# A change to a kernel

A Trainium2 kernel in raw Bass. Each change is traced through the code before it is run; then its result is given, and at the end why.

## The inputs

From the reference program:

~~~python
kernel_name = 'mk_perceiver_d2_seqx_r4_5ff850'
~~~

The reference program's inputs, by name, type and shape:

~~~text
x: float32 [64, 32, 256]
ctx_1024: float32 [64, 257, 256]
mask_BxSxS2_ik1: int32 [64, 32, 257]
L0_xattn_wq: float32 [256, 256]
L0_xattn_wk: float32 [256, 256]
L0_xattn_wv: float32 [256, 256]
L0_xattn_w_out: float32 [256, 256]
L0_attn_W1: float32 [256, 1536]
L0_attn_b1: float32 [1536]
L0_attn_W2: float32 [512, 256]
L0_attn_b2: float32 [256]
L0_attn_init_h: float32 [512]
L0_ffn_Wg: float32 [256, 8]
L0_ffn_W1: float32 [8, 256, 1024]
L0_ffn_b1: float32 [8, 1024]
L0_ffn_W2: float32 [8, 1024, 256]
L0_ffn_b2: float32 [8, 256]
L0_ffn_Ws1: float32 [256, 1024]
L0_ffn_bs1: float32 [1024]
L0_ffn_Ws2: float32 [1024, 256]
L0_ffn_bs2: float32 [256]
L1_xattn_wq: float32 [256, 256]
L1_xattn_bq: float32 [256]
L1_xattn_wk: float32 [256, 256]
L1_xattn_bk: float32 [256]
L1_xattn_wv: float32 [256, 256]
L1_xattn_bv: float32 [256]
L1_attn_Wq: float32 [256, 256]
L1_attn_bq: float32 [256]
L1_attn_Wk: float32 [256, 256]
L1_attn_bk: float32 [256]
L1_attn_Wv: float32 [256, 256]
L1_attn_bv: float32 [256]
L1_ffn_gate_w: float32 [16, 256]
L1_ffn_gate_bias: float32 [16]
L1_ffn_w1: float32 [16, 192, 256]
L1_ffn_w2: float32 [16, 256, 192]
L1_ffn_w3: float32 [16, 192, 256]
L1_ffn_ws1: float32 [192, 256]
L1_ffn_ws2: float32 [256, 192]
L1_ffn_ws3: float32 [192, 256]
~~~

## The kernel

This version passes the check below. Parts that the changes do not touch are left out, as marked.

~~~python
from contextlib import ExitStack
import numpy as np
import concourse.bass as bass
from concourse import mybir
F32 = mybir.dt.float32
BF16 = mybir.dt.bfloat16
F16 = mybir.dt.float16
I32 = mybir.dt.int32
U32 = mybir.dt.uint32
ALU = mybir.AluOpType
ACT = mybir.ActivationFunctionType
AX = mybir.AxisListType
P = 128
B, S, D = 64, 32, 256
SK = 257
T = B * S
# ... lines 17 to 19 left out
NT = T // P
# ... lines 21 to 25 left out
E1, I1, K1 = 16, 192, 4
# ... lines 27 to 33 left out
class Count:
    def __init__(self, sem, credit=0, unit=1):
        self.sem, self.credit, self.unit, self.base = sem, credit, unit, 0
    def at(self, n):
        return (n + self.credit + self.base) * self.unit
    def next(self):
        self.base += 1
        return self.at(0)
class Core:
    def __init__(self, nc, ctx, dram):
        self.nc, self.ctx, self.dram = nc, ctx, dram
        self.counts = []
    def sb(self, name, shape, dt=F32, ctx=None):
        if ctx is not None:
            name = f"{self.stage}_{name}"
        return (ctx or self.ctx).enter_context(self.nc.sbuf_tensor(name, shape, dt))
    def count(self, name, credit=0, unit=1):
        self.counts.append(Count(self.ctx.enter_context(self.nc.semaphore(name)), credit, unit))
        return self.counts[-1]
def group(g):
# ... lines 54 to 60 stand in the diff
    g = np.arange(16)[None, :]
    parts = {
        "ident": p == c,
        "pair": p // HD % 2 == np.arange(2 * S)[None, :] // S,
        "repeat": p % S == np.arange(2 * S)[None, :] % S,
        "causal": np.where((p // S == c // S) & (c <= p), 0.0, MASKED),
# ... lines 67 to 73 stand in the diff
def start(k):
    nc, d = k.nc, k.dram
    with nc.Block() as block:
        @block.sync
        def _(sp):
            for g in range(G):
                sp.dma_start(k.x[:, tiles_of(g), :], d["x"][g * TG:(g + 1) * TG, :].rearrange("(t p) d -> p t d", p=P)).then_inc(k.x_loaded[g].sem, 16)
        @block.scalar
        def _(act):
            act.dma_start(k.consts[:, :], d["consts"]).then_inc(k.consts_loaded.sem, 16)
        @block.gpsimd
        def _(pool):
            for s in k.counts:
                if s.credit:
                    pool.sem_inc(s.sem, s.credit * s.unit)
        @block.vector
        def _(dve):
            dve.memset(k.ones_row[:, :], 1.0)
            dve.memset(k.ones_h[:, :], 1.0)
            dve.memset(k.eps[:, :], EPS / NS ** 2)
# ... lines 94 to 104 left out
        self.fetch, self.prepare, self.rows, self.units = fetch, prepare, rows, units
def boundary(k, b):
    nc, ps = k.nc, k.ps
    H = NT // 2
    PB, TB = 0, 2
    k.entered += 1
    e = k.entered
    with ExitStack() as ctx, nc.Block() as block:
# ... lines 113 to 117 left out
        raw = [k.sb(f"raw_{n}", [P, k.dram[n].shape[0] // P, k.dram[n].shape[1]], ctx=ctx) for n in b.split]
# ... lines 119 to 129 left out
        def _(sp):
            for n, t in zip(b.split, raw):
                sp.dma_start(t[:, :, :], k.dram[n].rearrange("(c p) n -> p c n", p=P)).then_inc(k.split_loaded.sem, 16)
            for n in b.plain:
                sp.dma_start(k.w[n][:, :, :], k.dram[n].rearrange("(c p) n -> p c n", p=P)).then_inc(k.plain_loaded.sem, 16)
            if b.fetch:
                b.fetch(sp)
            if b.rows:
                for t in range(NT):
                    sp.wait_ge(k.l_low.sem, k.l_low.at(t + 1))
                    sp.dma_start(k.n_rows[t * P:(t + 1) * P, :], row[t % 4][:, :, :].rearrange("p x d -> p (x d)")).then_inc(k.l_rows[t % 4].sem, 16)
                for q in range(4):
                    sp.wait_ge(k.l_rows[q].sem, k.l_rows[q].at(NT // 4))
            sp.wait_ge(k.plain_loaded.sem, k.plain_loaded.at(len(b.plain)))
# ... lines 144 to 180 left out
                act.activation(k.ident_h[:, :], k.c["ident"], ACT.Copy).then_inc(k.ident_ready.sem, 1)
# ... lines 182 to 278 left out
    k.first = False
# ... lines 280 to 285 left out
        last = pe.matmul(k.ps[:, 4 + u % 4, :], w[:, c, m * P:(m + 1) * P], x[:, c, group(g)], start=(n == 0), stop=(n == len(products) - 1))
# ... lines 287 to 304 left out
def heads_attention(k, stage):
    nc, ps, c_ = k.nc, k.ps, k.c
# ... lines 307 to 327 left out
    with ExitStack() as ctx:
# ... lines 329 to 343 left out
        KB, VB, TB, OB, SB = 0, 1, 2, 3, 4
        wk, wv = k.w["L0_xattn_wk_t"], k.w["L0_xattn_wv_t"]
        pair = c_["pair"]
        def after(i, p, n):
            return i + (p + n) // 2, (p + n) % 2
        with nc.Block() as block:
            @block.sync
            def _(sp):
                def fetch(i, p):
                    b = 2 * i + p
                    sp.wait_ge(k.a_centred.sem, k.a_centred.at(b - 1))
                    sp.dma_start(ctx_t[p][:, :, :], k.dram["ctx_t"][bass.ds(b, 1), :, :].rearrange("o (c p) n -> p (o c) n", p=P)).then_inc(k.a_ctx[p].sem, 16)
                    sp.wait_ge(k.a_maskb.sem, k.a_maskb.at(b - 1))
                    for r in range(4):
                        sp.dma_start(mask_i[p][r * S:(r + 1) * S, :], k.dram["mask"][bass.ds(b, 1), :, :].rearrange("o s n -> (o s) n")).then_inc(k.a_mask[p].sem, 16)
                with sp.Fori(0, B // 2) as i:
                    fetch(i, 0)
                    fetch(i, 1)
            @block.tensor
            def _(pe):
# ... lines 364 to 385 left out
                def scores(i, p):
# ... lines 387 to 389 left out
                    for c in range(C):
                        for r in range(4):
                            rows = slice(r * S, (r + 1) * S)
# ... lines 393 to 395 left out
                    for c in range(C):
                        for r in range(4):
                            rows = slice(r * S, (r + 1) * S)
# ... lines 399 to 588 left out
    nc, ps = k.nc, k.ps
    N = 2
# ... lines 591 to 635 left out
            def _(act):
                act.activation(g_init[:, 0, :], init[:, 0, :], ACT.Sigmoid).then_inc(k.r_init.sem, 1)
                act.wait_ge(k.r_init.sem, 2)
                for u in range(G * J):
                    j, p = u % J, u % N
                    act.wait_ge(k.r_proj.sem, k.r_proj.at(u + 1))
                    if u >= N:
                        act.wait_ge(k.r_scan.sem, k.r_scan.at(u - N + 1))
                    for part in (1, 2, 0):
                        act.activation(sig[p][:, part, :], ps[:, 3 * (u % 2) + part, :], ACT.Sigmoid, scale=1 / (WS * NS), bias=bias1[:, 0, part * J + j:part * J + j + 1])
                    act.activation(val[p][:, :], ps[:, 3 * (u % 2), :], ACT.Identity, scale=1 / (WS * NS), bias=bias_half[:, j:j + 1]).then_inc(k.r_sig.sem, 1)
# ... lines 647 to 692 left out
            def _(pool):
                for t in range(NT):
                    pool.tensor_tensor(k.x[:, t, :], k.x[:, t, :], bias2[:, 0, :], ALU.add).then_inc(k.r_biased.sem, 1)
def top8(k, dve, values, v8, i8, i8f):
    for t in range(NT):
        last = dve.max(v8[:, t, :], values[:, t, :])
# ... lines 699 to 701 left out
        last = dve.max_index(i8[:, t, :], v8[:, t, :], values[:, t, :])
# ... lines 703 to 706 left out
class Mixture:
    def __init__(self, n, experts, chosen, blocks, width, shared_weight):
        self.n, self.E, self.K, self.blocks, self.width, self.shared_weight = n, experts, chosen, blocks, width, shared_weight
        self.tiles = T * chosen // P + experts - 1
# ... lines 711 to 725 stand in the diff
    E, K, NTL = mix.E, mix.K, mix.tiles
    LB, PB, SB = 7, 6, 5
    with ExitStack() as ctx, nc.Block() as block:
        hot = k.sb("hot", [P, K, E, NT], ctx=ctx)
# ... lines 730 to 735 left out
        need_i = k.sb("need_i", [P, E], I32, ctx=ctx)
        need = k.sb("need", [P, E], ctx=ctx)
        ones_e = k.sb("ones_e", [P, E], ctx=ctx)
# ... lines 739 to 744 stand in the diff
        hi_f = k.sb("hi_f", [P, K, NT], ctx=ctx)
# ... lines 746 to 753 stand in the diff
        def _(pe):
            for t in range(NT):
                products = [(w, x, c) for w, x in three(wg, (k.n_h, k.n_l)) for c in range(C)]
                for n, (w, x, c) in enumerate(products):
                    last = pe.matmul(ps[:, LB, t * E:(t + 1) * E], x[:, c, t * P:(t + 1) * P], w[:, c, :], start=(n == 0), stop=(n == len(products) - 1))
            last.then_inc(k.m_logits.sem, 1)
# ... lines 760 to 775 stand in the diff
        @block.sync
        def _(sp):
            first = mix.E * mix.blocks
            for q in range(mix.blocks):
                sp.wait_ge(k.t_wlow.sem, k.t_wlow.at(max(q - 1, 0)))
                sp.dma_start(raw[q % 2][:, :], k.dram[f"m{mix.n}_w"][first + q, :, :]).then_inc(k.t_raw[q % 2].sem, 16)
        @block.gpsimd
        def _(pool):
            first = mix.E * mix.blocks
            for q in range(mix.blocks):
                pool.wait_ge(k.t_raw[q % 2].sem, k.t_raw[q % 2].at(q // 2 + 1))
                pool.tensor_scalar(wh[:, first + q, :], raw[q % 2][:, :], WS, 1.0, ALU.mult, ALU.mult)
                pool.tensor_scalar(raw[q % 2][:, :], raw[q % 2][:, :], WS, 1.0, ALU.mult, ALU.mult).then_inc(k.t_cast.sem, 1)
                pool.wait_ge(k.t_cast.sem, k.t_cast.at(q + 1))
                pool.tensor_tensor(wl[:, first + q, :], raw[q % 2][:, :], wh[:, first + q, :], ALU.subtract).then_inc(k.t_wlow.sem, 1)
        @block.vector
        def _(dve):
# ... lines 793 to 796 left out
            dve.tensor_copy(iota_h[:, :], c_["iota"])
            choose(dve)
            iota = c_["iota"][:, 0:E].unsqueeze(2).broadcast_to([P, E, NT])
# ... lines 800 to 805 left out
            for kk in range(2, K):
                dve.tensor_tensor(tmp[:, :, :], tmp[:, :, :], hot[:, kk, :, :], ALU.add).then_inc(k.m_chain.sem, 1)
# ... lines 808 to 815 left out
            dve.tensor_scalar(need_i[:, :], upto[:, :, NT - 1], float(P - 1), None, ALU.add).then_inc(k.m_chain.sem, 1)
            dve.tensor_tensor(tmp[:, :, :], upto[:, :, :], total[:, :, :], ALU.subtract)
            dve.wait_ge(k.m_chain.sem, k.m_chain.next())
            dve.tensor_scalar(need_i[:, :], need_i[:, :], 7, None, ALU.arith_shift_right).then_inc(k.m_chain.sem, 1)
# ... lines 820 to 825 left out
            tile = c_["iota"][:, 0:NTL].unsqueeze(2).broadcast_to([P, NTL, E])
# ... lines 827 to 830 left out
            dve.scalar_tensor_tensor(place[:, :, :], begins[:, :].unsqueeze(2).broadcast_to([P, E, NT]), float(P), place[:, :, :], ALU.mult, ALU.add).then_inc(k.m_chain.sem, 1)
            dve.wait_ge(k.m_chain.sem, k.m_chain.next())
            dve.tensor_scalar(exp_f[:, 0:NTL], exp_f[:, 0:NTL], float(E - 1), None, ALU.min).then_inc(k.m_chain.sem, 1)
            dve.wait_ge(k.m_chain.sem, k.m_chain.next())
            for j in range(AT_ONCE - 2, -1, -1):
                digits = exp_f[:, AT_ONCE - 1:AT_ONCE - 1 + NTL] if j == AT_ONCE - 2 else packed[:, :]
                dve.scalar_tensor_tensor(packed[:, :], digits, float(E1), exp_f[:, j:j + NTL], ALU.mult, ALU.add).then_inc(k.m_chain.sem, 1)
                dve.wait_ge(k.m_chain.sem, k.m_chain.next())
            dve.tensor_copy(r.expert[:, :], packed[:, :])
            for kk in range(K):
                dve.tensor_tensor(hot[:, kk, :, :], hot[:, kk, :, :], place[:, :, :], ALU.mult).then_inc(k.m_chain.sem, 1)
                dve.wait_ge(k.m_chain.sem, k.m_chain.next())
# ... lines 843 to 864 stand in the diff
        s.base += n
def experts_of(k, eng, mix, r, s, n):
    packed = eng.value_load(r.expert[0:1, s:s + 1], min_val=0, max_val=E1 ** AT_ONCE - 1)
    return [k.nc.snap((packed >> 4 * j) & (E1 - 1), engines=[eng.engine], min_val=0, max_val=mix.E - 1) for j in range(n)]
class Experts:
    def __init__(self, k, eng, mix, r, tiles):
        self.k, self.eng, self.mix, self.r, self.tiles = k, eng, mix, r, tiles
# ... lines 872 to 882 left out
def first_tiles(k, mix, wh, wl, b1, r=None):
    nc, ps = k.nc, k.ps
    shared = r is None
    N = NT if shared else mix.tiles
    F = mix.feeds
    HALF, PER = F0 // 2, FC // 2
    UB, YB, XB = 0, 4, 6
    with ExitStack() as ctx, nc.Block() as block:
# ... lines 891 to 893 left out
        if shared:
            raw = [k.sb(f"raw{p}", [P, mix.width], ctx=ctx) for p in range(2)]
        else:
            y = [k.sb(f"{name}_y{p}", [P, D], ctx=ctx) for p in range(2)]
            rows = [k.sb(f"rows{b}", [P, 2 * D], F16, ctx=ctx) for b in range(4)]
# ... lines 899 to 904 left out
        def _(pe):
            experts = Experts(k, pe, mix, r, N)
            def turn(s):
                pe.wait_ge(k.t_rows[s % 4].sem, k.t_rows[s % 4].at(s // 4 + 1))
# ... lines 909 to 955 left out
        def _(act):
# ... lines 957 to 968 left out
            def cast(q):
                act.wait_ge(k.t_raw[q % 2].sem, k.t_raw[q % 2].at(q // 2 + 1))
                act.activation(wh[:, q, :], raw[q % 2][:, :], ACT.Copy, scale=WS).then_inc(k.t_cast.sem, 1)
            silu(0)
            silu(1)
            for s in range(N):
                if s + 2 < N:
                    silu(s + 2)
                if shared:
                    for q in range(s * F, (s + 1) * F):
# ... lines 979 to 985 stand in the diff
            def take(s):
                dve.wait_ge(k.t_trans.sem, k.t_trans.at(s + 1))
                dve.wait_ge(k.t_up.sem, k.t_up.at(2 * (s - 1)))
                dve.tensor_copy(x_s[s % 2][:, :, :, :].rearrange("p x c n -> p (x c n)"), ps[:, XB + s % 2, 0:D].bitcast(F16)).then_inc(k.t_xcopied.sem, 1)
            def split(s):
                dve.wait_ge(k.t_down.sem, k.t_down.at(s - 1))
                for n in range(2):
# ... lines 993 to 997 left out
                    dve.scalar_tensor_tensor(low, h, HS, high, ALU.mult, ALU.subtract).then_inc(k.t_low.sem, 1)
            def add(s):
                dve.wait_ge(k.t_down.sem, k.t_down.at(s + 1))
                dve.scalar_tensor_tensor(k.x[:, s, :], ps[:, YB + s % 2, 0:D], mix.shared_weight / (WS * HS), k.x[:, s, :], ALU.mult, ALU.add).then_inc(k.t_ycopied.sem, 1)
            def cast_low(q):
                dve.wait_ge(k.t_cast.sem, k.t_cast.at(q + 1))
                dve.scalar_tensor_tensor(wl[:, q, :], raw[q % 2][:, :], WS, wh[:, q, :], ALU.mult, ALU.subtract).then_inc(k.t_wlow.sem, 1)
# ... lines 1005 to 1010 left out
            for s in range(N):
# ... lines 1012 to 1015 left out
                if shared:
                    add(s)
                    for q in range(s * F, (s + 1) * F):
# ... lines 1019 to 1041 stand in the diff
        s.base += 2 * N
    if shared:
        for s in (k.t_cast, k.t_wlow):
            s.base += N * F
# ... lines 1046 to 1054 left out
def second_tiles(k, mix, wh, wl, r):
    nc, ps = k.nc, k.ps
    N = NT + mix.tiles
    R = 8
# ... lines 1059 to 1061 left out
    with ExitStack() as ctx, nc.Block() as block:
        h32 = [k.sb(f"h{b}", [P, 2, P], ctx=ctx) for b in range(4)]
        hs = [k.sb(f"hs{b}", [P, 3, P], F16, ctx=ctx) for b in range(4)]
        raw = [k.sb(f"raw{b}", [P, mix.width], ctx=ctx) for b in range(4)]
        y = [k.sb(f"y{b}", [P, D], ctx=ctx) for b in range(4)]
        rows = [k.sb(f"rows{b}", [P, 2 * D], F16, ctx=ctx) for b in range(R)]
# ... lines 1068 to 1075 left out
        def _(pe):
            shared, routed = Experts(k, pe, mix, None, NT), Experts(k, pe, mix, r, mix.tiles)
            def expert(u):
                return shared.of(u) if u < NT else routed.of(u - NT)
            def turn(u):
                s = u - NT
                pe.wait_ge(k.t_rows[s % R].sem, k.t_rows[s % R].at(s // R + 1))
# ... lines 1083 to 1086 left out
                last.then_inc(k.t_trans.sem, 1)
# ... lines 1088 to 1100 left out
            def descend(u, j):
                e, out, h = expert(u), ps[:, YB + u % 2, 0:D], hs[u % 4]
                if j == 0:
# ... lines 1104 to 1106 left out
                    else:
                        pe.wait_ge(k.t_ycopied.sem, k.t_ycopied.at(u - NT - 1))
# ... lines 1109 to 1127 left out
        def _(act):
            def take(u):
                s = u - NT
                act.wait_ge(k.t_trans.sem, k.t_trans.at(s + 1))
                act.wait_ge(k.t_up.sem, k.t_up.at(u - 3))
                act.activation(x_s[u % 4][:, :, :, :].rearrange("p x c n -> p (x c n)"), ps[:, XB + s % 2, 0:D].bitcast(F16), ACT.Copy).then_inc(k.t_xcopied.sem, 1)
# ... lines 1134 to 1137 left out
            def cast(e):
                act.wait_ge(k.t_raw[e % 4].sem, k.t_raw[e % 4].at(e // 4 + 1))
                act.activation(wh[:, e, :], raw[e % 4][:, :], ACT.Copy, scale=WS).then_inc(k.t_cast.sem, 1)
# ... lines 1141 to 1147 stand in the diff
            for u in range(N):
                if NT <= u + 3 < N:
                    take(u + 3)
# ... lines 1151 to 1157 left out
        def _(dve):
            def gate(u):
# ... lines 1160 to 1169 left out
                dve.tensor_tensor(z[REST:P, 2, :], h[0:REST, 1, :], z[0:REST, 2, :], ALU.subtract).then_inc(k.t_low.sem, 1)
# ... lines 1171 to 1173 left out
            def cast_low(e):
                dve.wait_ge(k.t_cast.sem, k.t_cast.at(e + 1))
                dve.scalar_tensor_tensor(wl[:, e, :], raw[e % 4][:, :], WS, wh[:, e, :], ALU.mult, ALU.subtract).then_inc(k.t_wlow.sem, 1)
# ... lines 1177 to 1184 left out
                    cast_low(e)
        @block.sync
        def _(sp):
# ... lines 1188 to 1203 stand in the diff
    for s in (k.t_cast, k.t_wlow):
        s.base += mix.E
    for s in (k.t_trans, k.t_xcopied, k.t_ycopied):
        s.base += mix.tiles
    for b in range(4):
        k.t_raw[b].base += mix.E // 4
# ... lines 1210 to 1216 stand in the diff
    with ExitStack() as ctx, nc.Block() as block:
        y = [k.sb(f"c_y{p}", [P, K, D], ctx=ctx) for p in range(4)]
        if biases is not None:
# ... lines 1220 to 1235 stand in the diff
                pe.wait_ge(k.m_cw.sem, k.m_cw.at(1))
                for t in range(NT):
                    last = pe.transpose(ps[0:E + 1, t // 4, (t % 4) * P:(t % 4 + 1) * P], cw[:, t, :], c_["ident"])
                last.then_inc(k.m_cwt.sem, 1)
                pe.wait_ge(k.g_weights.sem, k.g_weights.at(1))
                for s in range(NT // 2):
                    pe.wait_ge(k.g_based.sem, k.g_based.at(s - 3))
                    for t in (2 * s, 2 * s + 1):
                        last = pe.matmul(ps[:, CB + s % 4, t % 2 * D:(t % 2 + 1) * D], cw_t[:, t * P:(t + 1) * P], biases[:, :], start=True, stop=True)
                    last.then_inc(k.g_biased.sem, 1)
        @block.vector
        def _(dve):
            if biases is not None:
                dve.memset(cw[:, :, E:E + 1], mix.shared_weight)
                for n in range(K):
                    last = dve.tensor_tensor(hot[:, n, :, :], c_["iota"][:, 0:E].unsqueeze(1).broadcast_to([P, NT, E]), r.choice[:, :, n:n + 1].broadcast_to([P, NT, E]), ALU.is_equal)
                last.then_inc(k.m_chain.sem, 1)
                dve.wait_ge(k.m_chain.sem, k.m_chain.next())
                for n in range(K):
                    last = dve.tensor_tensor(hot[:, n, :, :], hot[:, n, :, :], r.w[:, n, :].unsqueeze(2).broadcast_to([P, NT, E]), ALU.mult)
                last.then_inc(k.m_chain.sem, 1)
                dve.wait_ge(k.m_chain.sem, k.m_chain.next())
# ... lines 1258 to 1283 stand in the diff
    return octets[:, bass.ds(q * size + 2 * lo, 2 * n)].bitcast(F16)
def stage_first_mixture_and_attentions(k):
    nc, ps = k.nc, k.ps
    mix = MIX0
# ... lines 1288 to 1292 left out
        boundary(k, Boundary(weights, rows=True))
# ... lines 1294 to 1299 left out
def route_first(k, mix, wh, wl, r, b1, b2):
    nc, ps = k.nc, k.ps
    with ExitStack() as ctx:
# ... lines 1303 to 1310 left out
        def choose(dve):
# ... lines 1312 to 1315 left out
            dve.tensor_tensor(ex[:, :, :], v8[:, :, :], v8[:, :, 0:1].broadcast_to([P, NT, 8]), ALU.subtract).then_inc(k.m_shift.sem, 1)
# ... lines 1317 to 1328 left out
            def _(sp):
                sp.dma_start(b1[:, :], k.dram["m0_b1"]).then_inc(k.m_bias.sem, 16)
                sp.dma_start(b2[:, :], k.dram["m0_b2"]).then_inc(k.m_bias.sem, 16)
                sp.wait_ge(k.m_bias.sem, 32)
        route(k, mix, k.w["L0_ffn_Wg"], wh, wl, scores, choose, r)
class Ring:
# ... lines 1335 to 1338 left out
        self.rows = k.sb("b_ctx", [P, self.SLOTS, QB, 2, D], ctx=ctx)
        self.last = k.sb("b_ctx_last", [QB, self.SLOTS, D], ctx=ctx)
# ... lines 1341 to 1343 left out
    def fetch_rows(self, eng, n):
        k, a = self.k, n % self.SLOTS
        rows = k.dram["ctx"][n * QB:(n + 1) * QB, :, :]
# ... lines 1347 to 1349 left out
QB = 4
# ... lines 1351 to 1368 left out
def single_attention(k, stage, qp_t, ring, combine_with):
    nc, ps, c_ = k.nc, k.ps, k.c
# ... lines 1371 to 1409 left out
    with ExitStack() as ctx:
# ... lines 1411 to 1419 left out
        SB, TB, OB, FB = 0, 3, 5, 7
# ... lines 1421 to 1424 left out
            def _(sp):
                for n in range(A, NQ):
                    sp.wait_ge(k.b_scored.sem, k.b_scored.at(n - A + 1))
                    ring.fetch_turned(sp, n)
                    sp.wait_ge(k.b_out.sem, k.b_out.at(n - A + 1))
                    ring.fetch_rows(sp, n)
            @block.gpsimd
            def _(pool):
                for t in range(NT):
                    pool.tensor_tensor(k.x[:, t, :], k.x[:, t, :], k.w["L1_xattn_bv"][:, 0, :], ALU.add)
# ... lines 1435 to 1452 left out
                    pe.transpose(ps[0:QB, TB + p, 2 * P:3 * P], pn_l[p][:, :], c_["ident"]).then_inc(k.b_trans.sem, 1)
# ... lines 1454 to 1482 left out
            def _(act):
                def exponential(n):
                    act.wait_ge(k.b_max.sem, k.b_max.at(n + 1))
                    act.wait_ge(k.b_normed.sem, k.b_normed.at(n - 2))
                    act.activation(probs[n % 3][:, :], ps[:, SB + n % 3, 0:SK], ACT.Exp, bias=neg_max[:, n:n + 1], accum_out=sums[:, n:n + 1]).then_inc(k.b_exp.sem, 1)
                def outputs(n):
                    act.wait_ge(k.b_out.sem, k.b_out.at(n + 1))
                    act.wait_ge(k.b_oturned.sem, k.b_oturned.at(n - 1))
                    act.activation(o_s[n % 2][:, :], ps[:, OB + n % 2, 0:D], ACT.Copy).then_inc(k.b_ocopied.sem, 1)
                def outputs_turned(n):
                    act.wait_ge(k.b_oturned.sem, k.b_oturned.at(n + 1))
                    act.activation(o_t[:, :, tokens(n)], ps[:, FB, 0:2 * P].rearrange("p (c q) -> p c q", c=C), ACT.Copy).then_inc(k.b_taken.sem, 1)
                exponential(0)
                exponential(1)
                for n in range(NQ + 2):
                    if n > 0 and n <= NQ:
                        outputs(n - 1)
                    if n + 2 < NQ:
                        exponential(n + 2)
                    if n > 1:
                        outputs_turned(n - 2)
# ... lines 1504 to 1515 left out
                    dve.tensor_scalar(pn_l[p][:, :], c_["sequence"], inv[:, n:n + 1], probs[n % 3][:, 2 * P:SK], ALU.mult, ALU.mult).then_inc(k.b_normed.sem, 1)
# ... lines 1517 to 1531 left out
def causal_attention(k, stage, q_t, k_t):
    nc, ps, c_ = k.nc, k.ps, k.c
# ... lines 1534 to 1536 left out
    with ExitStack() as ctx:
# ... lines 1538 to 1545 left out
        VB, SB, TB, OB = 0, 2, 5, 6
# ... lines 1547 to 1549 left out
        with nc.Block() as block:
            @block.gpsimd
            def _(pool):
                for t in range(NT):
                    pool.tensor_tensor(k.x[:, t, :], k.x[:, t, :], bias[:, 0, :], ALU.add).then_inc(k.c_biased.sem, 1)
# ... lines 1555 to 1572 left out
                    pe.transpose(ps[:, TB, 0:P], pn[t % 3][:, :], c_["ident"]).then_inc(k.c_trans.sem, 1)
# ... lines 1574 to 1593 left out
            def _(act):
                def take_values(t):
                    act.wait_ge(k.c_valued.sem, k.c_valued.at(t + 1))
                    act.wait_ge(k.c_out.sem, k.c_out.at(t - 3))
                    act.activation(v[t % 4][:, :], ps[:, VB + t % 2, 0:D], ACT.Copy, scale=1 / (WS * NS)).then_inc(k.c_vcopied.sem, 1)
                def exponential(t):
                    act.wait_ge(k.c_max.sem, k.c_max.at(t + 1))
                    act.wait_ge(k.c_normed.sem, k.c_normed.at(t - 2))
                    act.activation(probs[t % 3][:, :], ps[:, SB + t % 3, 0:P], ACT.Exp, scale=scale, bias=shift[:, t:t + 1], accum_out=sums[:, t:t + 1]).then_inc(k.c_exp.sem, 1)
                exponential(0)
                exponential(1)
                take_values(0)
                take_values(1)
                for t in range(2, NT):
                    exponential(t)
                    take_values(t)
            @block.vector
            def _(dve):
                def maximum(t):
                    dve.wait_ge(k.c_scored.sem, k.c_scored.at(t + 1))
                    dve.tensor_reduce(top[:, t:t + 1], ps[:, SB + t % 3, 0:P], AX.X, ALU.max, negate=True).then_inc(k.c_top.sem, 1)
# ... lines 1615 to 1651 left out
def stage_second_mixture(k):
    nc, ps = k.nc, k.ps
    mix = MIX1
    with ExitStack() as stage:
        r = Routing(k, mix, stage)
        weights = stage_weights(k, stage, ["L1_ffn_gate_bias"], ["L1_ffn_gate_w_t"])
        boundary(k, Boundary(weights, rows=True))
        with ExitStack() as ctx:
# ... lines 1660 to 1666 stand in the diff
    gate_bias = k.w["L1_ffn_gate_bias"]
    with ExitStack() as ctx:
        sc = k.sb("sc", [P, NT, E1], ctx=ctx)
        sb = k.sb("sbias", [P, NT, NG, EG], ctx=ctx)
        pair = k.sb("pair", [P, 6, NT, NG], ctx=ctx)
# ... lines 1672 to 1678 left out
        def scores(act):
            act.wait_ge(k.m_logits.sem, k.m_logits.at(1))
            act.activation(sc[:, :, :].rearrange("p t e -> p (t e)"), ps[:, 7, 0:NT * E1], ACT.Sigmoid, scale=1 / (WS * NS)).then_inc(k.m_expd.sem, 1)
        def choose(dve):
            dve.wait_ge(k.m_expd.sem, k.m_expd.at(1))
            flat = sb[:, :, :, :].rearrange("p t g e -> p t (g e)")
            dve.tensor_tensor(flat, sc[:, :, :], gate_bias[:, 0:1, :].broadcast_to([P, NT, E1]), ALU.add).then_inc(k.m_chain.sem, 1)
# ... lines 1686 to 1691 left out
            for n in range(1, len(pairs)):
                dve.tensor_tensor(pair[:, 0, :, :], pair[:, 0, :, :], pair[:, n, :, :], ALU.max).then_inc(k.m_chain.sem, 1)
# ... lines 1694 to 1699 left out
            dve.tensor_tensor(ranks[1], other, own, ALU.is_equal).then_inc(k.m_chain.sem, 1)
            dve.wait_ge(k.m_chain.sem, k.m_chain.next())
            earlier = c_["earlier"].unsqueeze(1).broadcast_to([P, NT, NG * NG])
            dve.tensor_tensor(rank[:, 1, :, :], rank[:, 1, :, :], earlier, ALU.mult).then_inc(k.m_chain.sem, 1)
# ... lines 1704 to 1706 left out
            dve.tensor_reduce(allowed[:, :, :], ranks[2], AX.X, ALU.add).then_inc(k.m_chain.sem, 1)
# ... lines 1708 to 1710 left out
            dve.tensor_tensor(masked[:, :, :].rearrange("p t (g e) -> p t g e", g=NG), sb[:, :, :, :], allowed[:, :, :].unsqueeze(3).broadcast_to([P, NT, NG, EG]), ALU.add).then_inc(k.m_chain.sem, 1)
# ... lines 1712 to 1714 left out
                last = dve.tensor_tensor(one[:, n, :, :], c_["iota"][:, 0:E1].unsqueeze(1).broadcast_to([P, NT, E1]), r.choice[:, :, n:n + 1].broadcast_to([P, NT, E1]), ALU.is_equal)
# ... lines 1716 to 1725 left out
            dve.tensor_reduce(z[:, 0, :], r.w[:, :, :].rearrange("p k t -> p t k"), AX.X, ALU.add).then_inc(k.m_chain.sem, 1)
# ... lines 1727 to 1733 left out
def build(nc, dram):
    with ExitStack() as ctx:
        k = Core(nc, ctx, dram)
        k.ps = ctx.enter_context(nc.psum_tensor("ps", [P, 8, 512], F32))
        k.x = k.sb("x_sb", [P, NT, D])
# ... lines 1739 to 1741 left out
        k.c, at = {}, 0
# ... lines 1743 to 1749 left out
        k.before_h = k.sb("before_h", [P, P], F16)
        k.ident_bf = k.sb("ident_bf", [P, P], BF16)
        k.repeat_bf = k.sb("repeat_bf", [P, 2 * S], BF16)
        k.causal_bf = k.sb("causal_bf", [P, P], BF16)
# ... lines 1754 to 1760 stand in the diff
        k.l_varied = k.count("l_varied")
        k.l_std = k.count("l_std")
        k.l_inv = k.count("l_inv")
# ... lines 1764 to 1812 left out
        k.m_chain = k.count("m_chain")
        k.m_logits = k.count("m_logits")
# ... lines 1815 to 1821 stand in the diff
        k.m_cwt = k.count("m_cwt")
        k.t_trans = k.count("t_trans", 8)
# ... lines 1824 to 1829 left out
        k.t_ycopied = k.count("t_ycopied", 2)
        k.t_added = k.count("t_added", 2)
        k.t_cast = k.count("t_cast", 2)
# ... lines 1833 to 1838 stand in the diff
        k.b_normed = k.count("b_normed", 3)
        k.b_tcopied = k.count("b_tcopied", 2)
# ... lines 1841 to 1861 left out
        k.out_stored = k.count("out_stored", unit=16)
        k.a_last = k.count("a_last", unit=16)
        k.m_bias = k.count("m_bias", unit=16)
        k.a_ctx = [k.count(f"a_ctx{p}", unit=16) for p in range(2)]
        k.a_mask = [k.count(f"a_mask{p}", unit=16) for p in range(2)]
        k.t_raw = [k.count(f"t_raw{p}", unit=16) for p in range(4)]
# ... lines 1868 to 1875 stand in the diff
        for s in STAGES:
# ... lines 1877 to 1887 stand in the diff
    T_ = np.transpose
    a = {
        "x": i["x"].reshape(T, D), "consts": const_table(),
        "ctx_t": T_(i["ctx_1024"], (0, 2, 1)), "ctx_last_t": i["ctx_1024"][:, SK - 1, :].T, "ctx": i["ctx_1024"], "mask": i["mask_BxSxS2_ik1"],
# ... lines 1892 to 1916 left out
def kernel(**inputs):
# ... lines 1918 to 1921 left out
    dram = {n: nc.dram_tensor(f"in_{n}", a.shape, mybir.dt.from_np(a.dtype), kind="ExternalInput").ap() for n, a in arrays.items()}
    dram["out"] = nc.dram_tensor("out_0_dram", [T, D], F32, kind="ExternalOutput").ap()
# ... lines 1924 to 1926 left out
~~~

## The check

Each version is built for the chip and then run in the instruction-level simulator with its race detector on. The run must end, and the outputs must be finite and agree with the reference within bounds. A version can fail by a data race, a semaphore race, a deadlock, NaN or inf, wrong values, a read of memory that it has not written, or a refusal by the build. The simulator fills memory that was never written with NaN and refuses most reads of bytes that still belong to an earlier tile. The race detector takes semaphore waits and drains, with what follows from them, as order. Queue order serves between TensorE's matmuls and transposes, except in the row-tile case below; on another engine it does not order a compute instruction's write after an earlier compute instruction's read, whatever the distance. It also counts as data races, when nothing orders them, two engines on one PSUM bank and 32-partition quadrant, reads included; two matmuls from different row tiles of one tiling mode into one bank and quadrant; and two Pool instructions in which different Q7 cores both read or both write the same 16 partitions, the cores being counted from each operand's start partition. A wait on an engine's compute instruction covers its earlier compute instructions. Most reads of SBUF or PSUM bytes last written under another tensor's name are refused, padding included.

## Change 1, to the kernel above

~~~diff
--- before.py
+++ after.py
@@ -54,7 +54,8 @@
     return bass.ds(g * TG, TG)
 def tiles_of(g):
     return slice(g * TG // P, (g + 1) * TG // P)
-CONST = {"ident": P, "pair": 2 * S, "repeat": 2 * S, "causal": P, "iota": P, "earlier": 16, "before": P, "token": NT, "sequence": P // S}
+SLOT_TILES = T * K1 // P + E1 - 1
+CONST = {"ident": P, "pair": 2 * S, "repeat": 2 * S, "causal": P, "iota": P, "earlier": 16, "before": P, "token": NT, "spare": SLOT_TILES, "sequence": P // S}
 def const_table():
     p = np.arange(P)[:, None]
     c = np.arange(P)[None, :]
@@ -67,7 +68,8 @@
         "iota": np.broadcast_to(c, (P, P)),
         "earlier": np.broadcast_to(g % 4 < g // 4, (P, 16)),
         "before": p < c,
-        "token": p + P * np.arange(NT)[None, :],
+        "token": 1 + p + P * np.arange(NT)[None, :],
+        "spare": 1 + K1 * T + p + P * np.arange(SLOT_TILES)[None, :],
         "sequence": p // S == np.arange(P // S)[None, :],
     }
     return np.concatenate([np.asarray(parts[n], np.float32) for n in CONST], axis=1)
@@ -711,15 +713,14 @@
         self.feeds = blocks * experts // NT
 MIX0 = Mixture(0, E0, K0, 4, F0, 0.1)
 MIX1 = Mixture(1, E1, K1, 1, 2 * C * I1 + 2 * D, 1.0)
-MAX_TILES = max(MIX0.tiles, MIX1.tiles)
 AT_ONCE = 6
 FC = F0 // P
 class Routing:
     def __init__(self, k, mix, ctx):
         self.w = k.sb("r_w", [P, mix.K, NT], ctx=ctx)
         self.choice = k.sb("r_choice", [P, NT, 8], ctx=ctx)
-        self.slot = k.sb("r_slot", [P, NT, mix.K], I32, ctx=ctx)
-        self.table = k.sb("r_table", [P, mix.tiles], I32, ctx=ctx)
+        self.token = k.sb("r_token", [P, mix.tiles], I32, ctx=ctx)
+        self.dest = k.sb("r_dest", [P, mix.tiles], I32, ctx=ctx)
         self.expert = k.sb("r_expert", [P, mix.tiles], I32, ctx=ctx)
 def route(k, mix, wg, wh, wl, scores, choose, r):
     nc, ps, c_ = k.nc, k.ps, k.c
@@ -739,6 +740,9 @@
         ends = k.sb("ends", [P, E], ctx=ctx)
         begins = k.sb("begins", [P, E], ctx=ctx)
         slot_f = k.sb("slot_f", [P, K, NT], ctx=ctx)
+        slot_i = k.sb("slot_i", [P, K, NT], I32, ctx=ctx)
+        which = k.sb("which", [P, K, NTL], ctx=ctx)
+        row_f = k.sb("row_f", [P, 4, NTL], ctx=ctx)
         lo_i = k.sb("lo_i", [P, K, NT], I32, ctx=ctx)
         hi_i = k.sb("hi_i", [P, K, NT], I32, ctx=ctx)
         lo_f = k.sb("lo_f", [P, K, NT], ctx=ctx)
@@ -746,8 +750,8 @@
         ends_le = k.sb("ends_le", [P, NTL, E], ctx=ctx)
         exp_f = k.sb("exp_f", [P, NTL + AT_ONCE - 1], ctx=ctx)
         packed = k.sb("packed", [P, NTL], ctx=ctx)
-        hot_lo = [k.sb(f"hot_lo{p}", [P, P], F16, ctx=ctx) for p in range(2)]
-        hot_hi = [k.sb(f"hot_hi{p}", [P, NTL], F16, ctx=ctx) for p in range(2)]
+        hot_lo = [k.sb(f"hot_lo{p}", [P, P], F16, ctx=ctx) for p in range(4)]
+        hot_hi = [k.sb(f"hot_hi{p}", [P, NTL], F16, ctx=ctx) for p in range(4)]
         iota_h = k.sb("iota_h", [P, P], F16, ctx=ctx)
         raw = [k.sb(f"shared_raw{p}", [P, mix.width], ctx=ctx) for p in range(2)]
         @block.tensor
@@ -760,16 +764,11 @@
             pe.wait_ge(k.m_counted.sem, k.m_counted.at(1))
             pe.matmul(ps[:, PB, 0:E * NT], k.before_h[:, :], any_h[:, :, :].rearrange("p e t -> p (e t)"), start=True, stop=True)
             pe.matmul(ps[:, PB, E * NT:2 * E * NT], k.ones_h[:, :], any_h[:, :, :].rearrange("p e t -> p (e t)"), start=True, stop=True).then_inc(k.m_prefixed.sem, 1)
-            def add_to_table(u, p, first, final):
-                pe.wait_ge(k.m_onehot.sem, k.m_onehot.at(u + 1))
-                pe.matmul(ps[:, SB, 0:NTL], hot_lo[p][:, :], hot_hi[p][:, :], start=first, stop=final).then_inc(k.m_placed.sem, 1)
             for kk in range(K):
-                add_to_table(kk, kk % 2, kk == 0, False)
-            with pe.Fori(1, NT - 1) as t:
-                for kk in range(K):
-                    add_to_table(t * K + kk, kk % 2, False, False)
-            for kk in range(K):
-                add_to_table((NT - 1) * K + kk, kk % 2, False, kk == K - 1)
+                for t in range(NT):
+                    u = kk * NT + t
+                    pe.wait_ge(k.m_onehot.sem, k.m_onehot.at(u + 1))
+                    pe.matmul(ps[:, SB, kk * NTL:(kk + 1) * NTL], hot_lo[u % 4][:, :], hot_hi[u % 4][:, :], start=(t == 0), stop=(t == NT - 1)).then_inc(k.m_placed.sem, 1)
         @block.scalar
         def _(act):
             scores(act)
@@ -843,22 +842,32 @@
                 last = dve.tensor_reduce(slot_f[:, kk, :], hot[:, kk, :, :].rearrange("p e t -> p t e"), AX.X, ALU.add)
             last.then_inc(k.m_chain.sem, 1)
             dve.wait_ge(k.m_chain.sem, k.m_chain.next())
-            dve.tensor_copy(r.slot[:, :, :].rearrange("p t k -> p k t"), slot_f[:, :, :]).then_inc(k.m_chain.sem, 1)
-            dve.wait_ge(k.m_chain.sem, k.m_chain.next())
-            dve.tensor_scalar(lo_i[:, :, :], r.slot[:, :, :].rearrange("p t k -> p k t"), P - 1, None, ALU.bitwise_and)
-            dve.tensor_scalar(hi_i[:, :, :], r.slot[:, :, :].rearrange("p t k -> p k t"), 7, None, ALU.arith_shift_right).then_inc(k.m_chain.sem, 1)
+            dve.tensor_copy(slot_i[:, :, :], slot_f[:, :, :]).then_inc(k.m_chain.sem, 1)
+            dve.wait_ge(k.m_chain.sem, k.m_chain.next())
+            dve.tensor_scalar(lo_i[:, :, :], slot_i[:, :, :], P - 1, None, ALU.bitwise_and)
+            dve.tensor_scalar(hi_i[:, :, :], slot_i[:, :, :], 7, None, ALU.arith_shift_right).then_inc(k.m_chain.sem, 1)
             dve.wait_ge(k.m_chain.sem, k.m_chain.next())
             dve.tensor_copy(lo_f[:, :, :], lo_i[:, :, :])
             dve.tensor_copy(hi_f[:, :, :], hi_i[:, :, :]).then_inc(k.m_chain.sem, 1)
             dve.wait_ge(k.m_chain.sem, k.m_chain.next())
-            with dve.Fori(0, NT) as t:
-                for kk in range(K):
-                    u, p = t * K + kk, kk % 2
-                    dve.wait_ge(k.m_placed.sem, k.m_placed.at(u - 1))
-                    dve.tensor_scalar(hot_lo[p][:, :], iota_h[:, :], lo_f[:, kk, bass.ds(t, 1)], c_["token"][:, bass.ds(t, 1)], ALU.is_equal, ALU.mult)
-                    dve.tensor_scalar(hot_hi[p][:, :], iota_h[:, 0:NTL], hi_f[:, kk, bass.ds(t, 1)], None, ALU.is_equal).then_inc(k.m_onehot.sem, 1)
+            for kk in range(K):
+                for t in range(NT):
+                    u = kk * NT + t
+                    dve.wait_ge(k.m_placed.sem, k.m_placed.at(u - 3))
+                    dve.tensor_scalar(hot_lo[u % 4][:, :], iota_h[:, :], lo_f[:, kk, t:t + 1], c_["token"][:, t:t + 1], ALU.is_equal, ALU.mult)
+                    dve.tensor_scalar(hot_hi[u % 4][:, :], iota_h[:, 0:NTL], hi_f[:, kk, t:t + 1], None, ALU.is_equal).then_inc(k.m_onehot.sem, 1)
             dve.wait_ge(k.m_placed.sem, k.m_placed.at(NT * K))
-            dve.tensor_copy(r.table[:, :], ps[:, SB, 0:NTL])
+            held = ps[:, SB, 0:K * NTL].rearrange("p (k n) -> p k n", k=K)
+            dve.scalar_tensor_tensor(which[:, :, :], held, 0.5, c_["iota"][:, 0:K].unsqueeze(2).broadcast_to([P, K, NTL]), ALU.is_gt, ALU.mult)
+            dve.tensor_reduce(row_f[:, 0, :], held.rearrange("p k n -> p n k"), AX.X, ALU.add).then_inc(k.m_chain.sem, 1)
+            dve.wait_ge(k.m_chain.sem, k.m_chain.next())
+            dve.tensor_reduce(row_f[:, 1, :], which[:, :, :].rearrange("p k n -> p n k"), AX.X, ALU.add)
+            dve.scalar_tensor_tensor(row_f[:, 2, :], row_f[:, 0, :], 0.5, c_["spare"][:, 0:NTL], ALU.is_lt, ALU.mult)
+            dve.tensor_scalar(r.token[:, :], row_f[:, 0, :], 1.0, 0.0, ALU.subtract, ALU.max).then_inc(k.m_chain.sem, 1)
+            dve.wait_ge(k.m_chain.sem, k.m_chain.next())
+            dve.scalar_tensor_tensor(row_f[:, 3, :], row_f[:, 1, :], float(T), row_f[:, 0, :], ALU.mult, ALU.add).then_inc(k.m_chain.sem, 1)
+            dve.wait_ge(k.m_chain.sem, k.m_chain.next())
+            dve.scalar_tensor_tensor(r.dest[:, :], row_f[:, 3, :], 1.0, row_f[:, 2, :], ALU.subtract, ALU.add)
     for s, n in ((k.m_logits, 1), (k.m_counted, 1),
                  (k.m_prefixed, 1), (k.m_onehot, NT * K), (k.m_placed, NT * K), (k.m_shift, 1), (k.m_expd, 1), (k.t_cast, mix.blocks),
                  (k.t_wlow, mix.blocks), (k.t_raw[0], (mix.blocks + 1) // 2), (k.t_raw[1], mix.blocks // 2)):
@@ -979,7 +988,8 @@
                         cast(q)
                 else:
                     act.wait_ge(k.t_down.sem, k.t_down.at(s + 1))
-                    act.wait_ge(k.t_stored[s % 2].sem, k.t_stored[s % 2].at(s // 2))
+                    if s >= 2:
+                        act.wait_ge(k.t_stored[s % 2].sem, k.t_stored[s % 2].at(s // 2))
                     act.activation(y[s % 2][:, :], ps[:, YB + s % 2, 0:D], ACT.Copy, scale=1 / (WS * HS)).then_inc(k.t_ycopied.sem, 1)
         @block.vector
         def _(dve):
@@ -1019,23 +1029,27 @@
                         cast_low(q)
         @block.sync
         def _(sp):
-            for s in range(N):
-                if shared:
-                    for q in range(s * F, (s + 1) * F):
-                        sp.wait_ge(k.t_wlow.sem, k.t_wlow.at(q - 1))
-                        sp.dma_start(raw[q % 2][:, :], k.dram[f"m{mix.n}_w"][q, :, :]).then_inc(k.t_raw[q % 2].sem, 16)
-                else:
-                    sp.wait_ge(k.t_ycopied.sem, k.t_ycopied.at(s + 1))
-                    sp.dma_start(k.y_rows[s * P:(s + 1) * P, :], y[s % 2][:, :]).then_inc(k.t_stored[s % 2].sem, 16)
-            if not shared:
-                for p in range(2):
-                    sp.wait_ge(k.t_stored[p].sem, k.t_stored[p].at((N + 1 - p) // 2))
+            if shared:
+                for q in range(N * F):
+                    sp.wait_ge(k.t_wlow.sem, k.t_wlow.at(q - 1))
+                    sp.dma_start(raw[q % 2][:, :], k.dram[f"m{mix.n}_w"][q, :, :]).then_inc(k.t_raw[q % 2].sem, 16)
         @block.gpsimd
         def _(pool):
+            def gather(s):
+                pool.wait_ge(k.t_trans.sem, k.t_trans.at(s - 3))
+                pool.indirect_dma_start(rows[s % 4][:, :], None, k.n_rows, bass.IndirectOffsetOnAxis(ap=r.token[:, s:s + 1], axis=0)).then_inc(k.t_rows[s % 4].sem, 16)
+            def scatter(s):
+                pool.wait_ge(k.t_ycopied.sem, k.t_ycopied.at(s + 1))
+                pool.indirect_dma_start(k.y_rows, bass.IndirectOffsetOnAxis(ap=r.dest[:, s:s + 1], axis=0), y[s % 2][:, :], None).then_inc(k.t_stored[s % 2].sem, 16)
             if not shared:
+                for s in range(4):
+                    gather(s)
                 for s in range(N):
-                    pool.wait_ge(k.t_trans.sem, k.t_trans.at(s - 3))
-                    pool.indirect_dma_start(rows[s % 4][:, :], None, k.n_rows, bass.IndirectOffsetOnAxis(ap=r.table[:, s:s + 1], axis=0)).then_inc(k.t_rows[s % 4].sem, 16)
+                    if s + 4 < N:
+                        gather(s + 4)
+                    scatter(s)
+                for p in range(2):
+                    pool.wait_ge(k.t_stored[p].sem, k.t_stored[p].at((N + 1 - p) // 2))
     for s in (k.t_down, k.t_ycopied):
         s.base += N
     for s in (k.t_up, k.t_act, k.t_high, k.t_low):
@@ -1141,7 +1155,8 @@
             def result(u):
                 s = u - NT
                 act.wait_ge(k.t_down.sem, k.t_down.at(u + 1))
-                act.wait_ge(k.t_stored[s % 4].sem, k.t_stored[s % 4].at(s // 4))
+                if s >= 4:
+                    act.wait_ge(k.t_stored[s % 4].sem, k.t_stored[s % 4].at(s // 4))
                 act.activation(y[s % 4][:, :], ps[:, YB + u % 2, 0:D], ACT.Copy, scale=1 / (WS * HS)).then_inc(k.t_ycopied.sem, 1)
             silu(0)
             silu(1)
@@ -1188,16 +1203,22 @@
             for e in range(mix.E):
                 sp.wait_ge(k.t_wlow.sem, k.t_wlow.at(e - 3))
                 sp.dma_start(raw[e % 4][:, :], k.dram[f"m{mix.n}_w"][e, :, :]).then_inc(k.t_raw[e % 4].sem, 16)
-            for s in range(mix.tiles):
-                sp.wait_ge(k.t_ycopied.sem, k.t_ycopied.at(s + 1))
-                sp.dma_start(k.y_rows[s * P:(s + 1) * P, :], y[s % 4][:, :]).then_inc(k.t_stored[s % 4].sem, 16)
-            for b in range(4):
-                sp.wait_ge(k.t_stored[b].sem, k.t_stored[b].at((mix.tiles + 3 - b) // 4))
         @block.gpsimd
         def _(pool):
+            def gather(s):
+                pool.wait_ge(k.t_trans.sem, k.t_trans.at(s - R + 1))
+                pool.indirect_dma_start(rows[s % R][:, :], None, k.n_rows, bass.IndirectOffsetOnAxis(ap=r.token[:, s:s + 1], axis=0)).then_inc(k.t_rows[s % R].sem, 16)
+            def scatter(s):
+                pool.wait_ge(k.t_ycopied.sem, k.t_ycopied.at(s + 1))
+                pool.indirect_dma_start(k.y_rows, bass.IndirectOffsetOnAxis(ap=r.dest[:, s:s + 1], axis=0), y[s % 4][:, :], None).then_inc(k.t_stored[s % 4].sem, 16)
+            for s in range(R - 2):
+                gather(s)
             for s in range(mix.tiles):
-                pool.wait_ge(k.t_trans.sem, k.t_trans.at(s - R + 1))
-                pool.indirect_dma_start(rows[s % R][:, :], None, k.n_rows, bass.IndirectOffsetOnAxis(ap=r.table[:, s:s + 1], axis=0)).then_inc(k.t_rows[s % R].sem, 16)
+                if s + R - 2 < mix.tiles:
+                    gather(s + R - 2)
+                scatter(s)
+            for b in range(4):
+                pool.wait_ge(k.t_stored[b].sem, k.t_stored[b].at((mix.tiles + 3 - b) // 4))
     for s in (k.t_up, k.t_act, k.t_gated, k.t_high, k.t_low, k.t_down):
         s.base += N
     k.t_added.base += NT
@@ -1210,7 +1231,7 @@
         k.t_stored[b].base += (mix.tiles + 3 - b) // 4
     for b in range(R):
         k.t_rows[b].base += (mix.tiles + R - 1 - b) // R
-def combine(k, mix, r, biases=None, fetch=None):
+def combine(k, mix, r, biases=None, fetch=None, out=None):
     nc, ps, c_ = k.nc, k.ps, k.c
     E, K = mix.E, mix.K
     CB = 4
@@ -1220,16 +1241,23 @@
             cw_t = k.sb("cw_t", [E + 1, T], ctx=ctx)
             hot = k.sb("cw_hot", [P, K, NT, E], ctx=ctx)
             cw = k.sb("cw", [P, NT, E + 1], ctx=ctx)
-        @block.gpsimd
-        def _(pool):
+        @block.sync
+        def _(sp):
+            chosen = k.y_rows[0:K * T, :].rearrange("(k t p) d -> t p k d", k=K, p=P)
+            def store(t):
+                sp.wait_ge(k.g_added.sem, k.g_added.at(t + 1))
+                sp.dma_start(out[t * P:(t + 1) * P, :], k.x[:, t, :]).then_inc(k.out_stored.sem, 16)
             for t in range(NT):
-                pool.wait_ge(k.g_added.sem, k.g_added.at(t - 3))
-                for n in range(K):
-                    pool.indirect_dma_start(y[t % 4][:, n, :], None, k.y_rows[0:mix.tiles * P, :], bass.IndirectOffsetOnAxis(ap=r.slot[:, t, n:n + 1], axis=0)).then_inc(k.t_rows[t % 4].sem, 16)
-        if fetch is not None:
-            @block.sync
-            def _(sp):
+                sp.wait_ge(k.g_added.sem, k.g_added.at(t - 3))
+                sp.dma_start(y[t % 4][:, :, :], chosen[t]).then_inc(k.g_load[t % 4].sem, 16)
+                if out is not None and t >= 4:
+                    store(t - 4)
+            if fetch is not None:
                 fetch(sp)
+            if out is not None:
+                for t in range(NT - 4, NT):
+                    store(t)
+                sp.wait_ge(k.out_stored.sem, k.out_stored.at(NT))
         if biases is not None:
             @block.tensor
             def _(pe):
@@ -1258,26 +1286,28 @@
                 dve.tensor_tensor(cw[:, :, 0:E], hot[:, 0, :, :], hot[:, 1, :, :], ALU.add).then_inc(k.m_cw.sem, 1)
                 dve.wait_ge(k.m_cwt.sem, k.m_cwt.at(1))
                 dve.tensor_copy(cw_t[:, :].rearrange("e (g n) -> e g n", g=G), ps[0:E + 1, 0:G, :]).then_inc(k.g_weights.sem, 1)
-            for t in range(NT):
-                x = k.x[:, t, :]
-                if biases is not None and t % 2 == 0:
+            for t in range(0, NT, 2):
+                pair = (t, t + 1)
+                if biases is not None:
                     both = k.x[:, t:t + 2, :].rearrange("p t d -> p (t d)")
                     dve.wait_ge(k.g_biased.sem, k.g_biased.at(t // 2 + 1))
                     dve.tensor_tensor(both, both, ps[:, CB + t // 2 % 4, :], ALU.add).then_inc(k.g_based.sem, 1)
                     dve.wait_ge(k.g_based.sem, k.g_based.at(t // 2 + 1))
-                dve.wait_ge(k.t_rows[t % 4].sem, k.t_rows[t % 4].at(K * (t // 4 + 1)))
                 for n in range(K):
-                    last = dve.scalar_tensor_tensor(x, y[t % 4][:, n, :], r.w[:, n, t:t + 1], x, ALU.mult, ALU.add)
-                    if n < K - 1:
-                        last.then_inc(k.m_chain.sem, 1)
-                        dve.wait_ge(k.m_chain.sem, k.m_chain.next())
-                last.then_inc(k.g_added.sem, 1)
+                    for q in pair:
+                        if n == 0:
+                            dve.wait_ge(k.g_load[q % 4].sem, k.g_load[q % 4].at(q // 4 + 1))
+                        else:
+                            dve.wait_ge(k.g_part.sem, k.g_part.at((K - 1) * q + n if q == t else (K - 1) * t + 2 * n))
+                        last = dve.scalar_tensor_tensor(k.x[:, q, :], y[q % 4][:, n, :], r.w[:, n, q:q + 1], k.x[:, q, :], ALU.mult, ALU.add)
+                        last.then_inc((k.g_part if n < K - 1 else k.g_added).sem, 1)
     k.g_added.base += NT
+    k.g_part.base += (K - 1) * NT
     if biases is not None:
         for s, n in ((k.m_cw, 1), (k.m_cwt, 1), (k.g_weights, 1), (k.g_biased, NT // 2), (k.g_based, NT // 2)):
             s.base += n
     for p in range(4):
-        k.t_rows[p].base += K * NT // 4
+        k.g_load[p].base += NT // 4
 def at_block(w, q, lo, n):
     size = 2 * w.shape[2]
     octets = w[:, :, :].rearrange("p q n -> p (q n)").bitcast(mybir.dt.uint8)
@@ -1660,7 +1690,7 @@
             wh, wl = (k.sb(f"m_w{x}", [P, E1 + 1, mix.width], F16, ctx=ctx) for x in "hl")
             route_second(k, mix, wh, wl, r)
             second_tiles(k, mix, wh, wl, r)
-        combine(k, mix, r)
+        combine(k, mix, r, out=k.dram["out"])
 def route_second(k, mix, wh, wl, r):
     nc, ps, c_ = k.nc, k.ps, k.c
     NG, EG = 4, E1 // 4
@@ -1754,7 +1784,7 @@
         k.w = {}
         k.entered = 0
         k.n_rows = nc.dram_tensor("n_rows", [T, 2 * D], F16, kind="Internal").ap()
-        k.y_rows = nc.dram_tensor("y_rows", [MAX_TILES * P, D], F32, kind="Internal").ap()
+        k.y_rows = nc.dram_tensor("y_rows", [K1 * T + SLOT_TILES * P, D], F32, kind="Internal").ap()
         k.l_made = k.count("l_made")
         k.l_added = k.count("l_added", 2)
         k.l_stats = k.count("l_stats")
@@ -1815,7 +1845,7 @@
         k.m_counted = k.count("m_counted")
         k.m_prefixed = k.count("m_prefixed")
         k.m_onehot = k.count("m_onehot", 2)
-        k.m_placed = k.count("m_placed", 2)
+        k.m_placed = k.count("m_placed", 4)
         k.m_shift = k.count("m_shift")
         k.m_expd = k.count("m_expd")
         k.m_cw = k.count("m_cw")
@@ -1833,6 +1863,7 @@
         k.t_wlow = k.count("t_wlow", 4)
         k.t_gated = k.count("t_gated")
         k.g_added = k.count("g_added", 8)
+        k.g_part = k.count("g_part")
         k.b_scored = k.count("b_scored", 4)
         k.b_out = k.count("b_out", 4)
         k.b_exp = k.count("b_exp", 3)
@@ -1868,8 +1899,9 @@
         k.l_rows = [k.count(f"l_rows{p}", unit=16) for p in range(4)]
         k.b_ctx_t = [k.count(f"b_ctx_t{p}", unit=16) for p in range(Ring.SLOTS)]
         k.b_ctx = [k.count(f"b_ctx{p}", unit=16) for p in range(Ring.SLOTS)]
+        k.g_load = [k.count(f"g_load{p}", unit=16) for p in range(4)]
         k.t_rows = [k.count(f"t_rows{p}", unit=16) for p in range(8)]
-        k.t_stored = [k.count(f"t_stored{p}", 1, unit=16) for p in range(4)]
+        k.t_stored = [k.count(f"t_stored{p}", unit=16) for p in range(4)]
         k.x_loaded = [k.count(f"x_loaded{g}", unit=16) for g in range(G)]
         start(k)
         stages = [stage_heads_and_recurrence, stage_first_mixture_and_attentions, stage_second_mixture]
@@ -1877,11 +1909,6 @@
             k.stage = stages[s].__name__
             k.first = s == STAGES[0]
             stages[s](k)
-        with nc.Block() as block:
-            @block.sync
-            def _(sp):
-                sp.dma_start(dram["out"].rearrange("(t p) d -> p t d", p=P), k.x[:, :, :]).then_inc(k.out_stored.sem, 16)
-                sp.wait_ge(k.out_stored.sem, k.out_stored.at(1))
 def columns(a):
     return np.ascontiguousarray(a.reshape(-1, P).T)
 def lay_out(i):
~~~

### Trace

1. Hunks in order.
   - Constants: `SLOT_TILES`, a new "spare" column group, "token" shifted by one.
   - `Routing`: `slot` and `table` become `token` and `dest`.
   - `route` buffers: `slot_i`, `which`, `row_f`, and four `hot_lo`/`hot_hi` buffers instead of two.
   - `route` PE loop: per-`kk` groups in PSUM bank `SB`, semaphores `m_onehot` and `m_placed`.
   - `route` DVE tail: the same loop, then `token` and `dest`.
   - `first_tiles`: `t_stored` wait guarded; the stores move to Pool as scatters into `y_rows`.
   - `second_tiles`: the same with four `y` and eight `rows` slots.
   - `combine`: plain loads on SP with `g_load`, stores of `out`, paired DVE accumulation with `g_part`.
   - `build`: `y_rows` size, `m_placed` credit 4, `g_part`, `g_load`, `t_stored` without credit, final store block removed.

2. Constants. T = 2048, P = 128, K1 = 4, E1 = 16, NT = 16, so `SLOT_TILES` = 64 + 15 = 79, equal to MIX1's `tiles`. "token" runs 1 to 2048, and 2048 is exact in F16, which `hot_lo` needs. "spare" runs from 8193 to 8193 + 10111 = 18304. `const_table` concatenates by `CONST` order, and `parts` has the "spare" key, so the table is whole.

3. PE loop in `route`. `ps[:, SB, kk * NTL:(kk + 1) * NTL]` for K = 4 ends at 316 of 512 columns. Could the start of group `kk` = 1 spoil group 0? `start=(t == 0)` clears the bits over the bank, not the data (the Trainium skill, PSUM page), and group 0 has had its last matmul at u = 15 before u = 16 starts. The groups are disjoint in columns and never open together. Closed.

4. `hot_lo` reuse. DVE waits `k.m_placed.at(u - 3)` with credit 4: u = 0 asks 1 and has 4; u = 4 asks 5, so matmul 0 has finished reading slot 0; u = 63 asks 64, so matmul 59 is done. PE waits `k.m_onehot.at(u + 1)`, credit 2: u = 0 asks 3, met only by the first pair's increment, which sits on `hot_hi` and covers the earlier `hot_lo`. The bases advance by `NT * K` for both.

5. Tail of `route`. `held` is read after `m_placed.at(NT * K)`. `which` and `row_f[:, 0]` precede one `m_chain` increment and wait. `row_f[:, 1]`, `row_f[:, 2]` and `r.token` precede the next. `row_f[:, 3]` has its own. Each increment has one `next()`. `dest` reads rows 2 and 3, both covered. Each instruction has only one PSUM tensor input.

6. Values of `dest`. A filled slot gives kk * 2048 + (token + 1) - 1. An empty slot gives 0 + 0 - 1 + spare = 8192 + p + 128 n, at most 18303, and `y_rows` has 8192 + 10112 = 18304 rows. All indices are distinct, so no row repeats within one scatter, which the DMA page of the Trainium skill requires. An empty slot's `token` is max(-1, 0) = 0, a valid row. `combine` reads rows 0 to K * T, all of them destinations of chosen slots.

7. `first_tiles`. Pool issues gathers 0 to 3, then gather(s + 4) and scatter(s). gather(4) waits `t_trans.at(1)`, so the transpose of tile 0 has read `rows[0]`. Does `scatter` hold back a gather that PE needs? While scatter(s) waits for copy s, gathers up to s + 4 are already issued. PE's exact lookahead is in omitted lines, but the two-slot `x_s` ring with `t_up.at(2 * (s - 1))` limits how far tiles are consumed ahead. ACT copy 2 waits `t_stored[0].at(1)`, scatter 0's full 16; copies 0 and 1 use untouched `y`. Scatter s + 2 follows copy s + 2, so one semaphore never has two scatters in flight. No deadlock shows in the printed lines.

8. `second_tiles`. Gathers 0 to 5, then gather(s + 6): gather(8) waits `t_trans.at(1)`, so `rows[0]` has been read. `y[s % 4]` is guarded from s = 4 by `t_stored[0].at(1)`. Final waits count (79 + 3 - b) // 4 = 20, 20, 20, 19. Removing the credit agrees with guarded waits and leaves the semaphore at zero for its first DMA. Consecutive scatters touch disjoint rows.

9. `combine` on SP. Load t waits `g_added.at(t - 3)`: t = 4 needs one finished tile before `y[0]` is overwritten, t = 15 needs twelve. `store(t - 4)` waits `at(t - 3)`. DVE raises `g_added` for t, then t + 1, so the count follows tile order. `out_stored` is waited only at the total of 16 stores.

10. `combine` on DVE, MIX0. The printed `hot[:, 0]` + `hot[:, 1]` sum fits K = 2. Pair t = 0: n = 0 raises `g_part` to 1 (tile 0) and 2 (tile 1). n = 1 waits 1 for tile 0 and 2 for tile 1. Both correct.

11. `combine` on DVE, MIX1, K = 4. Increments in the first pair run alternately: 1 is (n 0, tile 0), 2 is (0, tile 1), 3 is (1, tile 0), 4 is (1, tile 1), 5 is (2, tile 0), 6 is (2, tile 1). Does each wait reach the previous update of its tile? The expression is `(K - 1) * q + n if q == t else (K - 1) * t + 2 * n`.
   - Tile 1: n = 1, 2, 3 waits 2, 4, 6. Each is exactly the preceding update.
   - Tile 0: n = 1 waits 1, right. n = 2 waits 2, but the preceding update is increment 3. n = 3 waits 3, but it is increment 5.

   So n = 2 on tile 0 starts with `k.x[:, 0, :]` both input and output, while only increment 2 is known.

12. Can another wait cover it? Between (1, tile 0) and (2, tile 0) stands only (1, tile 1), which waits 2 as well. No drain is printed there, and no `g_load` wait occurs for n > 0. The n = 1 instruction reads and writes `k.x[:, 0, :]`; the n = 2 instruction reads and writes the same bytes. One intervening DVE operation may hide a stale read on silicon, as the Vector page of the Trainium skill measures, but on DVE the checker does not order a compute instruction's write after an earlier compute instruction's read by queue order, at any distance. The write of n = 2 after the read of n = 1 is thus unordered.

13. Other pairs. For t = 14 the offset is 42; tile 14 at n = 2 waits 44 and needs 45, at n = 3 waits 45 and needs 47. Every pair of MIX1 has the same gap, eight pairs, independent of timing of the other engines. `g_part.base` grows by 16 under MIX0, matching its increments, so the base does not repair it.

14. Ranking. Routing, gathers, scatters, loads and stores close on the printed lines. The under-counted `g_part` wait for the even tile at n = 2 and n = 3 is certain in MIX1's `combine`. Every wait is satisfiable, so it is no hang; the forecast is a data race on `k.x` between consecutive vector updates of one tile.

Verdict before the run: it fails with a data race (chance of passing: 4 in 100).

### Result

The version failed with a data race.

~~~text
RaceCondition: Single-core race (core 0)
READ(x_sb) without proper synchronization with prior op WRITE(x_sb) which is DVE instruction #2975, but this READ is only synchronized with DVE instructions through #2974.
Prior Instruction I-29976 : DVE TensorScalarPtr wait:S[g_part]>=17 out=[dt.float32@x_sb_set:[[4096, 128], [1, 256]]] in=[dt.float32@stage_second_mixture_c_y0_set+256:[[1024, 128], [1, 256]], dt.float32@stage_second_mixture_r_w_set+16:[[64, 128], [1, 1]], dt.float32@x_sb_set:[[4096, 128], [1, 256]]] op0=AluOpType.mult reverse0=False op1=AluOpType.add reverse1=False apply_transpose=False is_tensor_scalar_addr=False is_scalar_tensor_tensor=True is_tensor_tensor_scan=False negate_second_output=False  update:S[g_part]++1
Current Instruction I-29980 : DVE TensorScalarPtr wait:S[g_part]>=18 out=[dt.float32@x_sb_set:[[4096, 128], [1, 256]]] in=[dt.float32@stage_second_mixture_c_y0_set+512:[[1024, 128], [1, 256]], dt.float32@stage_second_mixture_r_w_set+32:[[64, 128], [1, 1]], dt.float32@x_sb_set:[[4096, 128], [1, 256]]] op0=AluOpType.mult reverse0=False op1=AluOpType.add reverse1=False apply_transpose=False is_tensor_scalar_addr=False is_scalar_tensor_tensor=True is_tensor_tensor_scan=False negate_second_output=False  update:S[g_part]++1
~~~

## Trying a fix

Steps 11 and 12 found this. With g_part.base at 16, the prior `g_part>=17` is n = 1 on tile 0 and the current `g_part>=18` is n = 2 on tile 0. Its predecessor raises the count to 19, so DVE #2975 stays uncovered.

~~~diff
--- before.py
+++ after.py
@@ -1299,5 +1299,5 @@
                             dve.wait_ge(k.g_load[q % 4].sem, k.g_load[q % 4].at(q // 4 + 1))
                         else:
-                            dve.wait_ge(k.g_part.sem, k.g_part.at((K - 1) * q + n if q == t else (K - 1) * t + 2 * n))
+                            dve.wait_ge(k.g_part.sem, k.g_part.at((K - 1) * t + 2 * n - 1 + q - t))
                         last = dve.scalar_tensor_tensor(k.x[:, q, :], y[q % 4][:, n, :], r.w[:, n, q:q + 1], k.x[:, q, :], ALU.mult, ALU.add)
                         last.then_inc((k.g_part if n < K - 1 else k.g_added).sem, 1)
~~~

The even tile now waits for 1, 3 and 5 past the pair's start, the odd tile for 2, 4 and 6: each the exact increment of the previous update of its tile. With K = 2 the waits stay 1 and 2. All awaited increments come earlier in the same queue, so no deadlock arises, and no buffer grows. What remains is a fault hidden behind the stop, in the later pairs, the stores of `out` or the values; the trace closes those parts. Chance of passing: 93 in 100.

The patched version passed the check.

The pass confirms that the even tile's wait was the fault the check met, and that the stores of `out` and the values hold in the simulator; the patched version was not run on a chip. The patch cures the fault: each update with n > 0 waits for exactly its tile's previous one. It adds no further order and keeps the interleaving of the two tiles. One count per tile of the pair would serve too.

## Why change 1 failed

A Vector read needs a wait or a drain that covers the prior Vector write of the same bytes; Vector queue order does not serve. The rule is the check's, and the message reports its breach. Before the change, the starting kernel waited on `m_chain.next()` after each update with n < K - 1, so each update was covered.

On a chip harm is not settled: the Trainium skill's Vector page says one intervening Vector operation removed the stale read in its measured cases, and (n = 1, tile 1) stands between.

The trace in hindsight. The forecast of a data race was right. Steps 11 and 13 decided it, and their counts hold. Step 12 closes on the write of n = 2 after the read of n = 1, whereas the message names the read of n = 2 after the write of n = 1; the missing wait is the same. Step 7 rested partly on left-out PE lines; the patched version's pass settles its deadlock question in the simulator. The trace named no second fault, and the run of the patched version showed none.

To carry over. When two accumulation chains are interleaved on one semaphore, list the increments in issue order for K above 2 and check that every wait is at least the index of that chain's previous update and at most the number of increments issued before it; K = 2 alone hides the error here.
